# A change to a kernel

A Trainium2 kernel in raw Bass. Each change is traced through the code before it is run; then its result is given, and at the end why.

## The inputs

From the reference program:

~~~python
kernel_name = 'mk_vit_tower_d2_tok_img768_r4_566277'
~~~

The reference program's inputs, by name, type and shape:

~~~text
x: float32 [32, 3, 96, 96]
L0_tok_W: float32 [192, 768]
L0_tok_b: float32 [192]
L0_attn_W_q: float32 [192, 192]
L0_attn_W_k: float32 [192, 192]
L0_attn_W_v: float32 [192, 192]
L0_ffn_input_ids: int32 [1, 512]
L0_ffn_gate_w: float32 [192, 8]
L0_ffn_gate_bias: float32 [8]
L0_ffn_w1: float32 [8, 192, 768]
L0_ffn_w2: float32 [8, 768, 192]
L0_ffn_w3: float32 [8, 192, 768]
L0_ffn_w1s: float32 [192, 768]
L0_ffn_w2s: float32 [768, 192]
L0_ffn_w3s: float32 [192, 768]
L1_attn_Wq: float32 [192, 192]
L1_attn_Wk: float32 [192, 192]
L1_attn_Wv: float32 [192, 192]
L1_attn_Wu: float32 [192, 192]
L1_attn_Wg: float32 [36, 192]
L1_attn_Wo: float32 [192, 192]
L1_attn_prior_mu: float32 [1, 1, 12, 16]
L1_attn_prior_log_tau: float32 [1, 1, 12, 1]
L1_ffn_shared_gate: float32 [192, 384]
L1_ffn_shared_up: float32 [192, 384]
L1_ffn_shared_down: float32 [384, 192]
L1_ffn_routed_gate: float32 [3, 192, 384]
L1_ffn_routed_up: float32 [3, 192, 384]
L1_ffn_routed_down: float32 [3, 384, 192]
L1_ffn_router_w: float32 [192, 3]
L1_ffn_routing_bias: float32 [3]
~~~

## The kernel

This version passes the check below. Parts that the changes do not touch are left out, as marked.

~~~python
from contextlib import ExitStack
import concourse.bass as bass
from concourse import mybir
F32 = mybir.dt.float32
F32R = mybir.dt.float32r
I32 = mybir.dt.int32
ALU = mybir.AluOpType
ACT = mybir.ActivationFunctionType
AX = mybir.AxisListType
IMAGES, CHANNELS, SIDE, PATCH = 32, 3, 96, 16
SEQ = (SIDE // PATCH) ** 2
TOK = IMAGES * SEQ
D = 192
P = 128
TILES = TOK // P
CH = 3
CHW = TOK // CH
# ... lines 18 to 23 left out
HALF = D // 2
# ... lines 25 to 29 left out
E0, F0 = 8, 768
E1, F1 = 3, 384
E1P = 4
PICKS = 2
WT = 256
WORKS = (PICKS * TOK - E0) // WT + E0
SLOTS = WORKS * WT
FULL = -(-TOK // WT)
LIMIT = 10.0
SILU_LIMIT = 9.999546021312976
NWA = 3 * D + E0 + E1P
# ... lines 41 to 47 stand in the diff
C_ID = 0
C_MASK = C_ID + P
C_TRI = C_MASK + GW
C_COS = C_TRI + GW
C_SIN = C_COS + HD
C_T = C_SIN + HD
C_RT = C_T + 1
C_NRT = C_RT + 1
C_LOW = C_NRT + 1
C_BEFORE = C_LOW + E0 * E0
# ... lines 58 to 64 stand in the diff
R_MU = R_RB + E1P
R_TAU = R_MU + D
NROWS = R_TAU + HEADS
PAIRS = [(g, min(g + 2, GROUPS)) for g in range(0, GROUPS, 2)]
CHAIN = [("us", 0), ("us", 1), ("st", 0), ("us", 2), ("et", 0), ("us", 3), ("cum", 0), ("st", 1), ("us", 4),
# ... lines 70 to 74 left out
OUT_ORDER = [(k, n) for c in range(CH) for k, n in [("t", g) for g in range(*BATCHES[c])] +
             [("f", t) for t in range(3 * c, 3 * c + 3)]]
OUT_BANKS = [7] * 7 + [(6, 7)[i % 2] for i in range(7, 20)]
OUTPUT = [(k, n, OUT_BANKS[i], next((OUT_ORDER[j] for j in range(i - 1, -1, -1) if OUT_BANKS[j] == OUT_BANKS[i]),
                                    None)) for i, (k, n) in enumerate(OUT_ORDER)]
OUT_AT = {7: (0, 1, 2), 8: (3, 4, 5), 9: (6,)}
class Moe:
    def __init__(self, experts, width):
        self.works = experts + 1
        self.width = width
        self.fc = width // P
# ... lines 86 to 88 left out
class Steps:
    def __init__(self, eng, sem):
        self.eng, self.sem, self.n = eng, sem, 0
    def step(self, ins):
        ins.then_inc(self.sem, 1)
        self.n += 1
    def settle(self):
        self.eng.wait_ge(self.sem, self.n)
# ... lines 97 to 99 left out
def tower(nc, patches, tokw, consts, rows, wa, l1w, wo, moe0w, moe0d, moe1w, xs, ys, out):
    with ExitStack() as ctx:
        def sb(name, shape, dt=F32, scope=ctx):
            return scope.enter_context(nc.sbuf_tensor(name, shape, dt))
        def sem(name):
            return ctx.enter_context(nc.semaphore(name))
        bank = [ctx.enter_context(nc.psum_tensor(f"bank{i}", [P, 512], F32)) for i in range(8)]
        H = sb("H", [P, TILES, D])
        Y = sb("Y", [P, TILES, 256])
# ... lines 109 to 112 left out
        const = sb("const", [P, NCONST])
# ... lines 114 to 127 left out
        comb = sb("comb", [P, TILES, E0])
# ... lines 129 to 146 left out
        smx = sb("smx", [P, TILES])
        smn = sb("smn", [P, TILES])
        wpick = sb("wpick", [P, PICKS, TILES])
        idx = sb("idx", [P, PICKS, TILES], I32)
        eidf = sb("eidf", [P, WORKS])
        eid = sb("eid", [P, WORKS], I32)
        r1a, r1b = ExitStack(), ExitStack()
        W0 = []
        with r1a:
            for b in range(2):
                W0.append(dict(
                    stage=sb(f"stage{b}", [P, 4 * F0], F32, r1a),
                    h=sb(f"w0h{b}", [P, 2, F0], F32R, r1a), l=sb(f"w0l{b}", [P, 2, F0], F32R, r1a),
# ... lines 160 to 166 stand in the diff
            with ExitStack() as s:
                patch = sb("patch", [P, PATCH_K * TOK], F32, s)
                tokw_sb = sb("tokw_sb", [P, PATCH_K, D], F32, s)
            with ExitStack() as s:
# ... lines 171 to 179 left out
            with ExitStack() as s:
                A0 = dict(s=[sb(f"a0s{b}", [P, CHW], F32, s) for b in range(2)],
                          t=[sb(f"a0t{b}", [P, CHW], F32, s) for b in range(2)],
                          h=[sb(f"a0h{b}", [P, MOE0.fc, CHW], F32, s) for b in range(2)])
                G = sb("G", [P, TILES, PICKS, D], F32, s)
# ... lines 185 to 210 left out
        ld_patch = [sem(f"ld_patch{j}") for j in range(5)]
        ld_tokw, ld_const, ld_row, ld_wo = sem("ld_tokw"), sem("ld_const"), sem("ld_row"), sem("ld_wo")
        ld_stage = [sem(f"ld_stage{b}") for b in range(2)]
        ld_stage1 = [sem(f"ld_stage1{b}") for b in range(2)]
        pads = sem("pads")
        split_hi, split_lo = sem("split_hi"), sem("split_lo")
        tok_done = sem("tok_done")
        dve_step, pool_step = sem("dve_step"), sem("pool_step")
        ln_var, ln_sd, ln_y, ln_xt, ln_hi, ln_lo = (sem("ln_" + s) for s in ("var", "sd", "y", "xt", "hi", "lo"))
        proj_done = sem("proj_done")
        proj_out = sem("proj_out")
        a0_s, a0_shift, a0_exp, a0_p, a0_pt, a0_ptc, a0_o, a0_back = (
            sem("a0_" + s) for s in ("s", "shift", "exp", "p", "pt", "ptc", "o", "back"))
        a0_oc, a0_add = sem("a0_oc"), sem("a0_add")
        rt_z, rt_neg, rt_e, rt_u, rt_ln, rt_sp, rt_sc = (
            sem("rt_" + s) for s in ("z", "neg", "e", "u", "ln", "sp", "sc"))
        rt1_z, rt1_b, rt1_p = sem("rt1_z"), sem("rt1_b"), sem("rt1_p")
        r_own, r_sel, r_pos, r_idx, r_eid = (sem("r_" + s) for s in ("own", "sel", "pos", "idx", "eid"))
        zeroed, zero_set, scattered = sem("zeroed"), sem("zero_set"), sem("scattered")
        ld_w2 = [sem(f"ld_w2{b}") for b in range(2)]
# ... lines 231 to 237 stand in the diff
             "acc_done")))]
        (l1_proj, l1_out, l1_chain, l1_read, l1_s, l1_ex, l1_eg, l1_tau, l1_zero) = (
            sem("l1_" + s) for s in ("proj", "out", "chain", "read", "s", "ex", "eg", "tau", "zero"))
        (l1_ra, l1_rb, l1_rope, l1_sq, l1_n2, l1_nr, l1_ck, l1_qw, l1_kw, l1_T, l1_Tc, l1_A, l1_Am, l1_O, l1_Oc) = (
            sem("l1_" + s) for s in ("ra", "rb", "rope", "sq", "n2", "nr", "ck", "qw", "kw", "T", "Tc", "A", "Am",
                                     "O", "Oc"))
        (l1_mu, l1_cen, l1_csq, l1_var, l1_std, l1_hr, l1_on, l1_oT, l1_oTc, l1_f, l1_h) = (
            sem("l1_" + s) for s in ("mu", "cen", "csq", "var", "std", "hr", "on", "oT", "oTc", "f", "h"))
        stored = sem("stored")
        def terms(weights, wcols, xcols):
            wh, wl, w2 = weights
# ... lines 249 to 256 left out
        W1b = Y[0:GW].rearrange("p a b -> p (a b)")[:, 0:GROUPS * D].rearrange("p (g d) -> p g d", d=D)
# ... lines 258 to 260 left out
        def _(sp):
            sp.dma_start(tokw_sb[:], tokw).then_inc(ld_tokw, 16)
            for j, (t0, t1) in enumerate(PBLK):
                a, b = t0 * P * PATCH_K, t1 * P * PATCH_K
                sp.dma_start(patch[:, a:b], patches[:, a:b]).then_inc(ld_patch[j], 16)
                if j == 0:
                    sp.dma_start(row[:], rows).then_inc(ld_row, 16)
                    sp.dma_start(const[:], consts).then_inc(ld_const, 16)
            sp.dma_start(W0[0]["stage"][:, 0:2 * NWA], wa).then_inc(ld_stage[0], 16)
            sp.dma_start(W0[1]["stage"][:, 0:2 * QKVG], l1w).then_inc(ld_stage[1], 16)
            sp.dma_start(wo_sb[:], wo).then_inc(ld_wo, 16)
            S = moe_sems[0]
            sp.wait_ge(split_lo, 2)
            sp.dma_start(W0[0]["stage"][:], moe0w[0]).then_inc(ld_stage[0], 16)
# ... lines 275 to 281 stand in the diff
            experts = {}
            def load_weights(n):
                if n >= 2:
                    sp.wait_ge(S["w_lo"], 4 * (n - 1))
                experts[n] = sp.value_load(eid[0:1, n - 1:n], min_val=1, max_val=E0)
                sp.dma_start(W0[n % 2]["stage"][:], moe0w[bass.ds(experts[n], 1)].rearrange(
                    "e p c -> (e p) c")).then_inc(ld_stage[n % 2], 16)
            def load_down(n):
                if n >= 2:
                    sp.wait_ge(S["down_ready"], 9 + 2 * (n - 2))
                sp.dma_start(W0[n % 2]["down"].rearrange("p a b -> p (a b)"), moe0d[bass.ds(
                    experts[n], 1)].rearrange("e p c -> (e p) c")).then_inc(ld_w2[n % 2], 16)
# ... lines 294 to 302 stand in the diff
            sp.wait_ge(scattered, 16 * PICKS * TILES)
            load_rows(1)
            load_rows(2)
            for n in range(2, WORKS + 1):
                if n > 2:
                    load_rows(n)
# ... lines 309 to 314 stand in the diff
                    sp.wait_ge(moe_sems[1]["w_lo"], MOE1.pieces * (n - 1))
                sp.dma_start(W1[n % 2]["stage"][:], moe1w[n]).then_inc(ld_stage1[n % 2], 16)
            last = (MOE1.works - 1) * TILES
            for c in range(CH):
                sp.wait_ge(moe_sems[1]["acc_done"], last + 3 * (c + 1))
                sp.dma_start(out.rearrange("(t p) d -> p t d", p=P)[:, 3 * c:3 * c + 3, :],
                             H[:, 3 * c:3 * c + 3, :]).then_inc(stored, 16)
            sp.wait_ge(stored, 16 * CH)
        def moe_pe(pe, m, W, A, S, n, odd, first, between={}):
            FC = m.fc
            def gate_up(c):
                if first:
                    pe.wait_ge(ln_lo, 20 + 2 * c)
                if c == 0:
                    pe.wait_ge(S["w_lo"], n * m.pieces + m.pieces)
                for fc in range(FC):
                    par = ((3 * odd + c) * FC + fc) % 2
                    if not (first and c == 0 and fc < 2):
# ... lines 333 to 402 left out
        def moe_weights_pool(pool, m, W, S, n, odd, pieces=None):
            for i in range(m.pieces) if pieces is None else pieces:
                if i or n:
                    pool.wait_ge(S["w_lo"], n * m.pieces + i)
                pool.wait_ge(S["w_hi"], n * m.pieces + (i + 1))
                src, hi, dst = split_lo_piece(m, W, odd, i)
                nc.gpsimd.tensor_tensor(dst, src, hi.bitcast(F32), ALU.subtract).then_inc(S["w_lo"], 1)
        def moe_act(act, m, W, A, S, L, n, odd, first, last, n_pairs, between={}):
            FC = m.fc
            for c in range(CH):
                for fc in range(FC):
# ... lines 414 to 418 left out
                    nc.scalar.activation(A["s"][par][:], bank[par][:, 0:CHW], ACT.Silu).then_inc(S["silu_ready"], 1)
# ... lines 420 to 440 left out
        def moe_acc(dve, m, S, n, c, weight):
            for t in range(3):
# ... lines 443 to 447 left out
                else:
                    dve.wait_ge(S["acc_done"], n * 9 + (tile - 8))
                    nc.vector.scalar_tensor_tensor(
                        out=H[:, tile, :], in0=bank[4 + (9 * n + tile) % 4][:, 0:D], scalar=weight(tile),
                        in1=H[:, tile, :], op0=ALU.mult, op1=ALU.add).then_inc(S["acc_done"], 1)
        def moe_dve(dve, m, A, S, n, odd, first, weight, before, between={}):
            FC = m.fc
            for c in range(CH):
                for fc in range(FC):
# ... lines 457 to 462 left out
                    nc.vector.tensor_tensor(A["hf"][par][:], bank[2 + par][:, 0:CHW], A["s"][par][:],
                                            ALU.mult).then_inc(S["h_ready"], 1)
# ... lines 465 to 472 left out
        FC0 = MOE0.fc
        S0, S1 = moe_sems
# ... lines 475 to 487 left out
        def e_gate_up(pe, q, n, par, c, units=range(MOE0.fc)):
            width = WT if c is None else CHW
            if units[0] == 0:
                if c is None:
                    pe.wait_ge(x_lo, n)
                pe.wait_ge(S0["w_lo"], n * 4 + 4)
            for fc in units:
                if c is not None or (isinstance(n, int) and n == 1 and fc < 2):
                    if not (isinstance(q, int) and q == 0 and fc < 2):
                        pe.wait_ge(S0["silu_ready"], q * FC0 + (fc - 1))
                elif not (isinstance(n, int) and n == 1 and fc == 2):
                    pe.wait_ge(S0["h_ready"], q * FC0 + (fc - 2))
                if not (isinstance(q, int) and q == 0 and fc < 2):
                    pe.wait_ge(S0["clip_ready"], q * FC0 + (fc - 1))
# ... lines 502 to 506 left out
                last.then_inc(S0["gu_ready"], 1)
        def e_down(pe, q, qpar, n, par, shared, loaded):
            pe.wait_ge(S0["h_ready"], q * FC0 + FC0)
            pe.wait_ge(ld_w2[par], loaded)
            for t in range(3 if shared else 2):
                if shared:
                    d = 3 * q + t
                    if d >= 2:
                        pe.wait_ge(S0["acc_done"], d - 1)
                elif isinstance(n, int) and n == 1:
                    pe.wait_ge(S0["acc_done"], 8 + t)
                else:
                    pe.wait_ge(y_done, n * 2 + (t - 3))
# ... lines 520 to 523 left out
                last.then_inc(S0["down_ready"], 1)
        def e_bank(qpar, t, shared):
            return 4 + ((qpar + t) % 2 if shared else (1 + t) % 2)
        def e_rows(pe, n, par, loaded):
            pe.wait_ge(ld_x[par], loaded)
            if not (isinstance(n, int) and n == 1):
                pe.wait_ge(x_lo, n - 1)
# ... lines 531 to 534 left out
            last.then_inc(x_T, 1)
        def e_split_act(act, n, par, i, staged, q):
            if i == 0:
                act.wait_ge(ld_stage[par], staged)
                if q is not None:
                    act.wait_ge(S0["gu_ready"], q * FC0)
            mat, two = i // 2, i % 2
            nc.scalar.activation(W0[par]["t" if two else "h"][:, mat, :],
                                 W0[par]["stage"][:, (2 * mat + two) * F0:(2 * mat + two + 1) * F0],
                                 ACT.Copy).then_inc(S0["w_hi"], 1)
        def e_split_low(engine, eng, n, par):
            for i in range(4):
                eng.wait_ge(S0["w_hi"], n * 4 + (i + 1))
                if i or not isinstance(n, int) or n:
                    eng.wait_ge(S0["w_lo"], n * 4 + i)
                mat, two = i // 2, i % 2
                src = W0[par]["stage"][:, (2 * mat + two) * F0:(2 * mat + two + 1) * F0]
                if two:
                    dst = W0[par]["t"][64:P, mat, :]
                    ins = engine.tensor_tensor(dst, src[64:P], dst.bitcast(F32), ALU.subtract)
                else:
# ... lines 556 to 562 stand in the diff
                if not routed and not (isinstance(q, int) and q == 0 and fc < 2):
# ... lines 564 to 573 stand in the diff
                n, par, used = rows
                act.wait_ge(x_T, n)
# ... lines 576 to 585 stand in the diff
            for fc in range(FC0):
                dve.wait_ge(S0["gu_ready"], q * FC0 + (fc + 1))
                nc.vector.tensor_scalar(A0["t"][fc % 2][:, 0:width], bank[2 + fc % 2][:, 0:width], LIMIT, -LIMIT,
                                        ALU.min, ALU.max).then_inc(S0["clip_ready"], 1)
                dve.wait_ge(S0["silu_ready"], q * FC0 + (fc + 1))
                dve.wait_ge(S0["clip_ready"], q * FC0 + (fc + 1))
                nc.vector.scalar_tensor_tensor(out=A0["h"][qpar][:, fc, 0:width], in0=e_silu(fc, width, width == WT),
                                               scalar=SILU_LIMIT, in1=A0["t"][fc % 2][:, 0:width], op0=ALU.min,
                                               op1=ALU.mult).then_inc(S0["h_ready"], 1)
                if fc in between:
                    between[fc]()
            if rows is not None:
                n, par = rows
                dve.wait_ge(x_hi, n)
                nc.vector.tensor_tensor(XWl[par][:], bank[6][:], XWh[par][:].bitcast(F32),
                                        ALU.subtract).then_inc(x_lo, 1)
            if before is not None:
                before()
        def e_acc(dve, c):
            for t in range(3):
# ... lines 606 to 614 stand in the diff
        @block.tensor
        def _(pe):
            def transposes(k, c):
                if (k, c) == (0, 0):
                    pe.wait_ge(ld_const, 16)
                pe.wait_ge(ln_y, 3 * k + c + 1)
                t0, t1 = LN_TILES[k][c]
                for half in range(2):
                    for t in range(t0, t1):
                        last = nc.tensor.transpose(bank[LN_BANKS[k][c][half]][:, (t - t0) * P:(t - t0 + 1) * P],
                                                   Y[:, t, half * P:(half + 1) * P], ident)
                last.then_inc(ln_xt, 1)
# ... lines 627 to 644 left out
            def project_qk(b, j):
                g0, g1 = BATCHES[b]
                n = (g1 - g0) * GW
                for i in range(4):
                    a, dst = i * HALF, ring(j + i)
# ... lines 650 to 652 left out
            def project_v(b, j):
                for i, a in enumerate(range(*BATCHES[b], 2)):
                    dst = ring(j + i)
# ... lines 656 to 781 left out
            def chain(i):
                kind, j = CHAIN[i]
# ... lines 784 to 814 left out
            for g in range(GROUPS):
# ... lines 816 to 820 left out
                pe.wait_ge(ln_lo, 12 + 2 * -(-min((g + 1) * GW, TOK) // CHW) if g != 6 else 18)
# ... lines 822 to 866 left out
            def head_out(i):
                kind, n, b, used = OUTPUT[i]
# ... lines 869 to 923 left out
        def _(act):
            def deviations(k, c):
                act.wait_ge(ln_var, 3 * k + c + 1)
                tc = slice(*LN_TILES[k][c])
                nc.scalar.activation(sd[:, tc], ve[:, tc], ACT.Sqrt).then_inc(ln_sd, 1)
            def high(k, c):
                act.wait_ge(ln_xt, 3 * k + c + 1)
# ... lines 931 to 950 left out
            def exponents(b):
                g0, g1 = BATCHES[b]
                act.wait_ge(a0_shift, b + 1)
                nc.scalar.activation(Pm[:, g0:g1, :], Pm[:, g0:g1, :], ACT.Exp,
                                     scale=float(D) ** -0.5).then_inc(a0_exp, 1)
# ... lines 956 to 997 left out
            e_split_act(act, 0, 0, 3, 32, None)
# ... lines 999 to 1005 left out
            def last_high():
                high(1, 2)
            def softplus():
                act.wait_ge(rt_neg, 1)
                nc.scalar.activation(rt[1][:], rt[1][:], ACT.Exp).then_inc(rt_e, 1)
                act.wait_ge(rt_u, 1)
# ... lines 1012 to 1039 stand in the diff
                act.wait_ge(l1_proj, g + 1)
                for half in range(2):
                    nc.scalar.activation(QK[:, g, half * L1H:(half + 1) * L1H],
                                         bank[(2 * g + half) % 6][0:GW, 0:L1H], ACT.Copy).then_inc(l1_out, 1)
            def exps(b):
# ... lines 1045 to 1090 left out
            def out_copies(steps):
                for i in steps:
                    kind, g, b, _ = OUTPUT[i]
# ... lines 1094 to 1161 left out
        def _(pool):
            nc.gpsimd.memset(zero[:], 0.0).then_inc(zero_set, 1)
            for x in (X01h, X01l, X2h, X2l):
                nc.gpsimd.memset(x[:, TOK:XW].bitcast(F32), 0.0).then_inc(pads, 1)
            for s, (st, wh, wl, w2, n) in enumerate(((0, WAh, WAl, WA2, NWA), (1, L1h, L1l, L12, QKVG))):
                stage = W0[st]["stage"]
                pool.wait_ge(split_hi, 2 * s + 1)
                pool.wait_ge(*((split_lo, 2 * s) if s else (pads, 4)))
                nc.gpsimd.tensor_tensor(wl[:], stage[:, 0:n], wh[:].bitcast(F32), ALU.subtract).then_inc(split_lo, 1)
                pool.wait_ge(split_hi, 2 * s + 2)
                pool.wait_ge(split_lo, 2 * s + 1)
                nc.gpsimd.tensor_tensor(w2[64:P, :], stage[64:P, n:2 * n], w2[64:P, :].bitcast(F32),
# ... lines 1174 to 1204 stand in the diff
                g0, g1 = PAIRS[j]
                n, hh = g1 - g0, HD // 2
                pool.wait_ge(l1_out, 2 * g1)
                src = QK[:, g0:g1, 0:2 * D].rearrange("p g (h d) -> p g h d", d=HD)
                B4 = rotB[j % 2][:, 0:n, :].rearrange("p g (h d) -> p g h d", d=HD)
                for i in range(2):
                    a, b = i * hh, (1 - i) * hh
                    table = const[0:GW, C_SIN + a:C_SIN + a + hh].unsqueeze(1).unsqueeze(1)
                    nc.gpsimd.tensor_tensor(B4[:, :, :, a:a + hh], src[:, :, :, b:b + hh],
                                            table.to_broadcast([GW, n, 2 * HEADS, hh]), ALU.mult).then_inc(l1_rb, 1)
# ... lines 1215 to 1247 left out
            for g in range(GROUPS):
# ... lines 1249 to 1262 left out
                pool.wait_ge(S1["w_lo"], i + 1)
# ... lines 1264 to 1268 left out
        def _(dve):
            own = Steps(dve, dve_step)
            def statistics(k, c):
# ... lines 1272 to 1278 left out
                nc.vector.tensor_scalar(ve[:, t0:t1], mv[:, t0:t1, 1], EPS, None, ALU.add).then_inc(ln_var, 1)
            def normal(k, c):
# ... lines 1281 to 1287 left out
                nc.vector.tensor_copy(Y[:, t0:t1, D:256], Y[:, t0:t1, P:D]).then_inc(ln_y, 1)
# ... lines 1289 to 1307 left out
            def share(sc, E, comb_out, clip):
                rnk = rt[5][:, 0:TILES * E]
                own.link(nc.vector.scalar_tensor_tensor(out=rnk, in0=rnk, scalar=1.5, in1=sc, op0=ALU.is_lt,
                                                        op1=ALU.mult))
                own.link(nc.vector.tensor_reduce(rsum[0][:], rnk.rearrange("p (t e) -> p t e", e=E), AX.X, ALU.add))
                if clip:
                    own.link(nc.vector.tensor_scalar(rsum[0][:], rsum[0][:], 1e-6, None, ALU.max))
                own.link(nc.vector.reciprocal(rsum[1][:], rsum[0][:]))
                own.link(nc.vector.tensor_tensor(comb_out, rnk.rearrange("p (t e) -> p t e", e=E),
                                                 rsum[1][:].unsqueeze(2).to_broadcast([P, TILES, E]), ALU.mult))
# ... lines 1318 to 1337 left out
            def divide(b):
# ... lines 1339 to 1344 left out
                nc.vector.tensor_tensor(pm, pm, rr[:, g0:g1].unsqueeze(2).to_broadcast([GW, n, GW]),
                                        ALU.mult).then_inc(a0_p, 1)
# ... lines 1347 to 1388 left out
            z, e, u, l, sc = (rt[i][:] for i in range(5))
# ... lines 1390 to 1409 left out
            def choose():
# ... lines 1411 to 1413 left out
                for t in range(TILES):
                    ins = nc.vector.tensor_tensor(selsum[:, (t + 1) * E0:(t + 2) * E0], selsum[:, t * E0:(t + 1) * E0],
# ... lines 1416 to 1423 left out
            lower = const[:, C_LOW:C_LOW + E0 * E0].rearrange("p (e j) -> p e j", j=E0)
            def bases():
# ... lines 1426 to 1428 left out
                own.link(nc.vector.tensor_tensor(
                    k0, count[:].unsqueeze(2).to_broadcast([P, E0, FULL]),
                    const[:, C_FULL:C_FULL + FULL].unsqueeze(1).to_broadcast([P, E0, FULL]), ALU.is_gt))
                own.link(nc.vector.tensor_reduce(works[:], k0, AX.X, ALU.add))
                k1 = rk[1][:, 0:E0 * E0].rearrange("p (e j) -> p e j", j=E0)
                own.link(nc.vector.tensor_tensor(k1, lower, works[:].unsqueeze(1).to_broadcast(ee), ALU.mult))
                own.link(nc.vector.tensor_reduce(base[:], k1, AX.X, ALU.add))
                own.link(nc.vector.tensor_scalar(count[:], base[:], float(WT), 1.0, ALU.mult, ALU.add))
            def slots():
                own.link(nc.vector.tensor_tensor(te(slot[:]), te(bank[7][:, 0:TILES * E0]),
                                                 count[:].unsqueeze(1).to_broadcast([P, TILES, E0]), ALU.add))
                own.link(nc.vector.tensor_tensor(slot[:], slot[:], sel[:], ALU.mult))
                own.step(nc.vector.tensor_reduce(smx[:], te(slot[:]), AX.X, ALU.max))
# ... lines 1442 to 1447 stand in the diff
                own.link(nc.vector.tensor_tensor(works[:], works[:], base[:], ALU.add))
                k0 = rk[0][:, 0:WORKS * E0].rearrange("p (k e) -> p k e", e=E0)
                own.link(nc.vector.tensor_tensor(
                    k0, const[:, C_WORK:C_WORK + WORKS].unsqueeze(2).to_broadcast([P, WORKS, E0]),
                    works[:].unsqueeze(1).to_broadcast([P, WORKS, E0]), ALU.is_ge))
                own.link(nc.vector.tensor_reduce(eidf[:], k0, AX.X, ALU.add))
                nc.vector.tensor_scalar(eid[:], eidf[:], 1.0, float(E0), ALU.add, ALU.min).then_inc(r_eid, 1)
            def weights():
                own.link(nc.vector.tensor_tensor(te(rt[0][:]), te(slot[:]), smx[:].unsqueeze(2).to_broadcast(
                    [P, TILES, E0]), ALU.is_equal))
                own.link(nc.vector.tensor_tensor(te(rt[0][:]), te(rt[0][:]), comb[:], ALU.mult))
                own.step(nc.vector.tensor_reduce(wpick[:, 0, :], te(rt[0][:]), AX.X, ALU.add))
                own.link(nc.vector.tensor_tensor(te(rt[1][:]), comb[:], te(rt[0][:]), ALU.subtract))
# ... lines 1461 to 1464 left out
            e_dve(dve, 0, 0, CHW, None, None, None,
                  {1: lambda: low(1, 2), 2: scores, 3: lambda: compare(u, E0), 4: choose})
            e_dve(dve, 1, 1, CHW, None, None, lambda: e_acc(dve, 0), {1: placed, 2: experts})
            e_dve(dve, 2, 0, CHW, 3, None, lambda: e_acc(dve, 1))
            e_split_low(nc.vector, dve, 1, 1)
# ... lines 1470 to 1486 stand in the diff
            dve.wait_ge(l1_tau, 2)
            own.step(nc.vector.tensor_tensor(tmu[:].rearrange("p (h d) -> p h d", d=HD),
                                             row[0:GW, R_MU:R_MU + D].rearrange("p (h d) -> p h d", d=HD),
                                             tau[:].unsqueeze(2).to_broadcast([GW, HEADS, HD]), ALU.mult))
            own.link(nc.vector.tensor_scalar(tden[:], tau[:], t_col, None, ALU.add))
# ... lines 1492 to 1498 stand in the diff
                            out=H[:, t, :], in0=G[:, t, j, :], scalar=wpick[:, j, t:t + 1], in1=H[:, t, :],
                            op0=ALU.mult, op1=ALU.add))
                    own.settle()
            for c in range(CH):
# ... lines 1503 to 1508 left out
            def chain(i):
                kind, j = CHAIN[i]
                b = bank[CHAIN_BANK[i]]
                g0, g1 = (PAIRS if kind == "us" else BATCHES)[j]
                n = g1 - g0
                dve.wait_ge(l1_chain, i + 1)
                if kind == "us":
# ... lines 1516 to 1522 left out
                    nc.vector.tensor_tensor(ES[:, g0:g1, HEADS:2 * HEADS], UB[:, g0:g1],
                                            tden[:].unsqueeze(1).to_broadcast([GW, n, HEADS]),
                                            ALU.mult).then_inc(l1_s, 1)
# ... lines 1526 to 1535 left out
                else:
# ... lines 1537 to 1548 left out
                    nc.vector.tensor_tensor(ga, cum[:, :, HEADS:2 * HEADS], be, ALU.mult).then_inc(l1_read, 1)
# ... lines 1550 to 1552 left out
            def cosines(j):
# ... lines 1554 to 1557 left out
                nc.vector.tensor_tensor(gw(rotA[j % 2][:, 0:n, :]), gw(QK[:, g0:g1, 0:2 * D]),
                                        table.to_broadcast([GW, n, 2 * HEADS, HD]), ALU.mult).then_inc(l1_ra, 1)
# ... lines 1560 to 1564 left out
            def widen_queries(j):
# ... lines 1566 to 1576 left out
                nc.vector.tensor_tensor(CK[o][:, 1, 0:n, :], ES[:, g0:g1, HEADS:2 * HEADS],
                                        rn[o][:, 0:n, HEADS:2 * HEADS], ALU.mult).then_inc(l1_ck, 1)
# ... lines 1579 to 1586 left out
                for i in range(3):
                    ins = nc.vector.tensor_tensor(
# ... lines 1589 to 1594 left out
            def masks(g):
                if g >= 2:
                    dve.wait_ge(l1_O, g - 1)
                for k in range(3):
                    dve.wait_ge(l1_A, 3 * g + k + 1)
                    nc.vector.tensor_tensor(
                        AT[g % 2][:, 4 * k:4 * k + 4, :], bank[3 + k][0:GW, 0:4 * GW].rearrange(
                            "p (h q) -> p h q", q=GW),
                        tri.unsqueeze(1).to_broadcast([GW, 4, GW]), ALU.mult).then_inc(l1_Am, 1)
            def head_means(b):
# ... lines 1605 to 1607 left out
                nc.vector.tensor_scalar(HM[:, g0:g1], HM[:, g0:g1], 1.0 / HD, None, ALU.mult).then_inc(l1_mu, 1)
# ... lines 1609 to 1618 left out
            def add_outputs(steps):
                for i in steps:
                    kind, t, b, _ = OUTPUT[i]
# ... lines 1622 to 1696 left out
def kernel(**inputs):
# ... lines 1698 to 1706 left out
    x = np.concatenate([x[:, :, j:min(j + 2 * P, TOK)].reshape(P, -1) for j in range(0, TOK, 2 * P)], axis=1)
    tokw = a["L0_tok_W"].T.reshape(PATCH_K, P, D).transpose(1, 0, 2)
    consts = np.zeros((P, NCONST), np.float32)
    consts[:, C_ID:C_ID + P] = np.eye(P)
    i = np.arange(GW)
    same = (i[:, None] // SEQ) == (i[None, :] // SEQ)
    consts[:GW, C_MASK:C_MASK + GW] = np.where(same, 0.0, -1e30)
    consts[:GW, C_TRI:C_TRI + GW] = same & (i[:, None] <= i[None, :])
    inv = np.float32(1.0) / np.float32(10000.0) ** (np.arange(0, HD, 2, dtype=np.float32) / np.float32(HD))
    ang = (i % SEQ).astype(np.float32)[:, None] * inv[None, :]
    consts[:GW, C_COS:C_COS + HD] = np.repeat(np.cos(ang), 2, axis=1)
    consts[:GW, C_SIN:C_SIN + HD] = np.repeat(np.sin(ang), 2, axis=1) * np.where(np.arange(HD) < HD // 2, -1, 1)
    t = (i % SEQ + 1).astype(np.float32)
    consts[:GW, C_T], consts[:GW, C_RT], consts[:GW, C_NRT] = t, 1 / t, -1 / t
    e = np.arange(E0)
    consts[:, C_LOW:C_LOW + E0 * E0] = (e[None, :] < e[:, None]).astype(np.float32).reshape(1, -1)
    p = np.arange(P)
    consts[:, C_BEFORE:C_BEFORE + P] = p[:, None] < p[None, :]
# ... lines 1725 to 1730 stand in the diff
    wa = two(np.concatenate([a["L0_attn_W_q"], a["L0_attn_W_k"], a["L0_attn_W_v"], a["L0_ffn_gate_w"],
                             a["L1_ffn_router_w"], np.zeros((D, 1), np.float32)], axis=1))
    wg = a["L1_attn_Wg"].reshape(HEADS, 3, D)
    l1w = two(np.concatenate([a["L1_attn_Wq"].T, a["L1_attn_Wk"].T, a["L1_attn_Wu"].T, a["L1_attn_Wv"].T,
                              wg[:, 0].T, wg[:, 1].T], axis=1))
    wo = a["L1_attn_Wo"].T.reshape(2, HALF, D).transpose(1, 0, 2)
    def expert(gate, up, down, m):
        return np.concatenate([two(gate), two(up), down.reshape(m.fc, P, D).transpose(1, 0, 2).reshape(P, -1)], axis=1)
# ... lines 1739 to 1742 left out
             for j in range(E1)]
    arrays = {"patches": x, "tokw": tokw, "consts": consts, "rows": rows, "wa": wa, "l1w": l1w, "wo": wo,
              "moe0w": np.stack(moe0)[:, :, :4 * F0], "moe0d": np.stack(moe0)[:, :, 4 * F0:], "moe1w": np.stack(moe1)}
    arrays = {k: np.ascontiguousarray(v, dtype=np.float32) for k, v in arrays.items()}
# ... lines 1747 to 1754 stand in the diff
~~~

## The check

Each version is built for the chip and then run in the instruction-level simulator with its race detector on. The run must end, and the outputs must be finite and agree with the reference within bounds. A version can fail by a data race, a semaphore race, a deadlock, NaN or inf, wrong values, a read of memory that it has not written, or a refusal by the build. The simulator fills memory that was never written with NaN and refuses most reads of bytes that still belong to an earlier tile.

## Change 1, to the kernel above

~~~diff
--- before.py
+++ after.py
@@ -41,7 +41,10 @@
 EPS = 1e-5
 LN_TILES = (((0, 4), (4, 7), (7, 9)),) + (((0, 3), (3, 6), (6, 9)),) * 3
 LN_BANKS = (((5, 6), (7, 0), (1, 4)), ((4, 5), (4, 5), (7, 4)), ((0, 1), (6, 7), (0, 1)), ((4, 5), (4, 5), (7, 6)))
-ZW = 1536
+MARK = 2
+XW1 = D + MARK
+SPARE = 2 * WT
+ZW = SLOTS // P * XW1 // 4
 RING = (5, 6, 2)
 S_BANK, PT_BANK, PV_BANK = (3, 7, 0), (1, 1, 0), ((3, 4), (7, 1), (2, 6))
 BACK = ((0, 2, 3), (2, 3, 4), (3, 5, 7), (5, 6, 1), (6, 8, 6), (8, 9, 3))
@@ -58,7 +61,10 @@
 C_ONE = C_BEFORE + P
 C_FULL = C_ONE + P
 C_WORK = C_FULL + FULL
-NCONST = C_WORK + WORKS
+C_TOKEN = C_WORK + WORKS
+C_SLOT = C_TOKEN + TILES
+C_SPARE = C_SLOT + WT // P
+NCONST = C_SPARE + 2 * WT // P
 R_TOKB = 0
 R_GB = R_TOKB + D
 R_RB = R_GB + E0
@@ -160,7 +166,10 @@
                     t=sb(f"w0t{b}", [P, 2, F0], F32R, r1a), down=sb(f"w0d{b}", [P, MOE0.fc, D], F32, r1a)))
             with ExitStack() as s:
                 zero = sb("zero", [P, ZW], F32, s)
-            XR = [sb(f"XR{b}", [P, WT // P, 256], F32, r1a) for b in range(2)]
+            XR = [sb(f"XR{b}", [P, WT // P, 256 + MARK], F32, r1a) for b in range(2)]
+            home = [sb(f"home{b}", [P, WT // P], I32, r1a) for b in range(4)]
+            here = sb("here", [P, WT // P], F32, r1a)
+            first = sb("first", [P, WT // P], F32, r1a)
             XWh = [sb(f"XWh{b}", [P, 2 * WT], F32R, r1a) for b in range(2)]
             XWl = [sb(f"XWl{b}", [P, 2 * WT], F32R, r1a) for b in range(2)]
             YO = [sb(f"YO{b}", [P, WT // P, D], F32, r1a) for b in range(2)]
@@ -231,7 +240,8 @@
         ld_x = [sem(f"ld_x{b}") for b in range(2)]
         st_y = [sem(f"st_y{b}") for b in range(2)]
         ld_g = [sem(f"ld_g{c}") for c in range(CH)]
-        x_T, x_hi, x_lo, y_done = (sem(s) for s in ("x_T", "x_hi", "x_lo", "y_done"))
+        x_T, x_hi, x_lo, x_home, y_done = (sem(s) for s in ("x_T", "x_hi", "x_lo", "x_home", "y_done"))
+        marked, here_set, first_set = (sem(s) for s in ("marked", "here_set", "first_set"))
         moe_sems = [{k: sem(f"moe{m}_{k}") for k in names} for m, names in enumerate((
             ("w_hi", "w_lo", "gu_ready", "silu_ready", "clip_ready", "h_ready", "down_ready", "acc_done"),
             ("w_hi", "w_lo", "gu_ready", "silu_ready", "h_ready", "hh_ready", "hl_ready", "down_ready",
@@ -275,7 +285,7 @@
             sp.dma_start(W0[0]["down"].rearrange("p a b -> p (a b)"), moe0d[0]).then_inc(ld_w2[0], 16)
             sp.wait_ge(zero_set, 1)
             xz = xs.rearrange("(p j) d -> p (j d)", p=P)
-            for j in range(SLOTS // P * D // ZW):
+            for j in range(4):
                 sp.dma_start(xz[:, j * ZW:(j + 1) * ZW], zero[:]).then_inc(zeroed, 16)
             sp.wait_ge(split_lo, 4)
             sp.wait_ge(r_eid, 1)
@@ -294,9 +304,10 @@
             def load_rows(n):
                 if n >= 3:
                     sp.wait_ge(x_T, n - 2)
+                    sp.wait_ge(x_home, n - 2)
                 rows = xs[(n - 1) * WT:n * WT, :].rearrange("(a p) d -> p a d", p=P)
-                sp.dma_start(XR[n % 2][:, :, 0:D], rows).then_inc(ld_x[n % 2], 16)
-                sp.dma_start(XR[n % 2][:, :, D:256], rows[:, :, P:D]).then_inc(ld_x[n % 2], 16)
+                sp.dma_start(XR[n % 2][:, :, 0:D], rows[:, :, 0:D]).then_inc(ld_x[n % 2], 16)
+                sp.dma_start(XR[n % 2][:, :, D:256 + MARK], rows[:, :, P:XW1]).then_inc(ld_x[n % 2], 16)
             load_weights(1)
             load_down(1)
             load_weights(2)
@@ -309,6 +320,13 @@
                 if n < WORKS:
                     load_weights(n + 1)
                 load_down(n)
+            for par in range(2):
+                sp.wait_ge(st_y[par], 16 * WORKS)
+            for c in range(CH):
+                for j in range(PICKS):
+                    a = SPARE + j * TOK + c * CHW
+                    sp.dma_start(G[:, 3 * c:3 * c + 3, j, :], ys[a:a + CHW, :].rearrange(
+                        "(t p) d -> p t d", p=P)).then_inc(ld_g[c], 16)
             sp.wait_ge(ln_var, 3 * CH)
             for n in range(MOE1.works):
                 if n >= 2:
@@ -556,7 +574,7 @@
                     ins = engine.tensor_tensor(W0[par]["l"][:, mat, :], src, W0[par]["h"][:, mat, :].bitcast(F32),
                                                ALU.subtract)
                 ins.then_inc(S0["w_lo"], 1)
-        def e_act(act, q, width, following, rows, store, between={}):
+        def e_act(act, q, width, following, rows, between={}):
             routed = width == WT
             for fc in range(FC0):
                 act.wait_ge(S0["gu_ready"], q * FC0 + (fc + 1))
@@ -564,10 +582,8 @@
                     act.wait_ge(S0["h_ready"], q * FC0 + (fc - 1))
                 nc.scalar.activation(e_silu(fc, width, routed), bank[gate_bank(fc, routed)][:, 0:width],
                                      ACT.Silu).then_inc(S0["silu_ready"], 1)
-                if following is not None and 1 <= fc <= 4:
-                    e_split_act(act, *following[:2], fc - 1, *following[2:])
-                if store is not None and fc == 5:
-                    e_store(act, *store)
+                if following is not None and fc < 4:
+                    e_split_act(act, *following[:2], fc, *following[2:])
                 if fc in between:
                     between[fc]()
             if rows is not None:
@@ -576,10 +592,6 @@
                 if used is not None:
                     act.wait_ge(S0["gu_ready"], used)
                 nc.scalar.activation(XWh[par][:], bank[6][:], ACT.Copy).then_inc(x_hi, 1)
-        def e_store(act, n, par):
-            act.wait_ge(y_done, n * 2)
-            dst = ys[bass.ds(n - 1, 1)] if not isinstance(n, int) else ys[n - 1:n]
-            act.dma_start(dst.rearrange("w (a p) d -> p (w a) d", p=P), YO[par][:]).then_inc(st_y[par], 16)
         def e_dve(dve, q, qpar, width, freed, rows, before, between={}):
             if freed is not None:
                 dve.wait_ge(S0["down_ready"], freed)
@@ -606,9 +618,20 @@
                 dve.wait_ge(S0["down_ready"], 3 * c + t + 1)
                 nc.vector.tensor_tensor(H[:, 3 * c + t, :], bank[e_bank(c % 2, t, True)][:, 0:D], H[:, 3 * c + t, :],
                                         ALU.add).then_inc(S0["acc_done"], 1)
-        def e_copy(dve, n, par, stored_):
-            if stored_ is not None:
-                dve.wait_ge(st_y[par], stored_)
+        def e_home(dve, n, par):
+            dve.wait_ge(x_lo, n)
+            dve.wait_ge(here_set, n)
+            nc.vector.tensor_tensor(first[:], XR[par][:, :, 257], here[:], ALU.is_equal).then_inc(first_set, 1)
+            dve.wait_ge(first_set, 2 * n - 1)
+            nc.vector.tensor_scalar(here[:], here[:], float(WT), None, ALU.add).then_inc(here_set, 1)
+            nc.vector.scalar_tensor_tensor(out=first[:], in0=first[:], scalar=-float(TOK), in1=XR[par][:, :, 256],
+                                           op0=ALU.mult, op1=ALU.add).then_inc(first_set, 1)
+            dve.wait_ge(first_set, 2 * n)
+            nc.vector.tensor_tensor(home[n % 4][:], first[:], const[:, C_SPARE + par * 2:C_SPARE + par * 2 + 2],
+                                    ALU.max).then_inc(x_home, 1)
+        def e_copy(dve, n, par):
+            if n > 2:
+                dve.wait_ge(st_y[par], 32 * ((n - 1) // 2))
             for t in range(WT // P):
                 dve.wait_ge(S0["down_ready"], n * 2 + (8 + t))
                 nc.vector.tensor_copy(YO[par][:, t, :], bank[e_bank(0, t, False)][:, 0:D]).then_inc(y_done, 1)
@@ -1012,28 +1035,23 @@
                 nc.scalar.activation(rt[3][:], rt[2][:], ACT.Ln).then_inc(rt_ln, 1)
                 act.wait_ge(rt_sp, 1)
                 nc.scalar.activation(rt[4][:], rt[3][:], ACT.Sqrt).then_inc(rt_sc, 1)
-            e_act(act, 0, CHW, None, None, None, {1: last_high, 2: softplus})
-            e_act(act, 1, CHW, None, None, None)
-            e_act(act, 2, CHW, None, None, None)
+            e_act(act, 0, CHW, None, None, {1: last_high, 2: softplus})
+            e_act(act, 1, CHW, None, None)
+            e_act(act, 2, CHW, None, None)
             for n in (1, 2):
                 for i in range(4):
                     e_split_act(act, n, n % 2, i, 16 * n + 16, None if n == 1 else 2)
             act.wait_ge(x_T, 1)
             nc.scalar.activation(XWh[1][:], bank[6][:], ACT.Copy).then_inc(x_hi, 1)
-            e_act(act, 3, WT, None, (2, 0, None), None)
-            e_act(act, 4, WT, (3, 1, 48, 4), (3, 1, 24), None)
-            e_act(act, 5, WT, (4, 0, 64, 5), (4, 0, 30), (1, 1))
-            e_act(act, 6, WT, (5, 1, 64, 6), (5, 1, 36), (2, 0))
+            e_act(act, 3, WT, None, (2, 0, None))
+            e_act(act, 4, WT, (3, 1, 48, 4), (3, 1, 24))
+            e_act(act, 5, WT, (4, 0, 64, 5), (4, 0, 30))
+            e_act(act, 6, WT, (5, 1, 64, 6), (5, 1, 36))
             with act.Fori(0, (WORKS - 6) // 2, 1) as i:
-                e_act(act, i * 2 + 7, WT, (i * 2 + 6, 0, i * 16 + 80, i * 2 + 7), (i * 2 + 6, 0, i * 12 + 42),
-                      (i * 2 + 3, 1))
-                e_act(act, i * 2 + 8, WT, (i * 2 + 7, 1, i * 16 + 80, i * 2 + 8), (i * 2 + 7, 1, i * 12 + 48),
-                      (i * 2 + 4, 0))
-            e_act(act, WORKS + 1, WT, (WORKS, 0, 8 * WORKS + 32, WORKS + 1), (WORKS, 0, FC0 * (WORKS + 1)),
-                  (WORKS - 3, 1))
-            e_act(act, WORKS + 2, WT, None, None, (WORKS - 2, 0))
-            e_store(act, WORKS - 1, 1)
-            e_store(act, WORKS, 0)
+                e_act(act, i * 2 + 7, WT, (i * 2 + 6, 0, i * 16 + 80, i * 2 + 7), (i * 2 + 6, 0, i * 12 + 42))
+                e_act(act, i * 2 + 8, WT, (i * 2 + 7, 1, i * 16 + 80, i * 2 + 8), (i * 2 + 7, 1, i * 12 + 48))
+            e_act(act, WORKS + 1, WT, (WORKS, 0, 8 * WORKS + 32, WORKS + 1), (WORKS, 0, FC0 * (WORKS + 1)))
+            e_act(act, WORKS + 2, WT, None, None)
             act.wait_ge(l1_tau, 1)
             nc.scalar.activation(tau[:], tau[:], ACT.Exp).then_inc(l1_tau, 1)
             def project(g):
@@ -1174,31 +1192,37 @@
                                         ALU.subtract).then_inc(split_lo, 1)
             pool.wait_ge(split_lo, 4)
             e_split_low(nc.gpsimd, pool, 0, 0)
-            pool.wait_ge(zeroed, 16 * (SLOTS // P * D // ZW))
+            pool.wait_ge(zeroed, 16 * 4)
+            pool.wait_ge(ln_xt, 6)
+            nc.gpsimd.tensor_copy(Y[:, :, D], const[:, C_TOKEN:C_TOKEN + TILES]).then_inc(marked, 1)
+            pool.wait_ge(marked, 1)
             pool.wait_ge(r_idx, 1)
             pool.wait_ge(S0["w_lo"], 4)
             for t in range(TILES):
                 for j in range(PICKS):
                     nc.gpsimd.indirect_dma_start(
                         out=xs, out_offset=bass.IndirectOffsetOnAxis(ap=idx[:, j, t:t + 1], axis=0),
-                        in_=Y[:, t, 0:D], in_offset=None).then_inc(scattered, 16)
+                        in_=Y[:, t, 0:XW1], in_offset=None).then_inc(scattered, 16)
             pool.wait_ge(scattered, 16 * PICKS * TILES)
             e_split_low(nc.gpsimd, pool, 2, 0)
-            with pool.Fori(0, (WORKS - 4) // 2, 1) as i:
-                e_split_low(nc.gpsimd, pool, i * 2 + 3, 1)
-                e_split_low(nc.gpsimd, pool, i * 2 + 4, 0)
-            e_split_low(nc.gpsimd, pool, WORKS - 1, 1)
-            e_split_low(nc.gpsimd, pool, WORKS, 0)
+            def send_home(n, par):
+                pool.wait_ge(x_home, n)
+                for t in range(WT // P):
+                    pool.wait_ge(y_done, n * 2 + (t - 1))
+                    nc.gpsimd.indirect_dma_start(
+                        out=ys, out_offset=bass.IndirectOffsetOnAxis(ap=home[n % 4][:, t:t + 1], axis=0),
+                        in_=YO[par][:, t, :], in_offset=None).then_inc(st_y[par], 16)
+            for n in range(3, WORKS + 1):
+                if n > 4:
+                    pool.wait_ge(st_y[n % 2], 16 * (n - 4 + n % 2))
+                e_split_low(nc.gpsimd, pool, n, n % 2)
+                pool.wait_ge(S0["w_lo"], 4 * n + 4)
+                if n > 3:
+                    send_home(n - 3, 1 - n % 2)
+            for n in range(WORKS - 2, WORKS + 1):
+                send_home(n, n % 2)
             for par in range(2):
-                pool.wait_ge(st_y[par], 8 * WORKS)
-            for t in range(TILES):
-                for j in range(PICKS):
-                    nc.gpsimd.indirect_dma_start(
-                        out=G[:, t, j, :], out_offset=None, in_=ys.rearrange("w s d -> (w s) d"),
-                        in_offset=bass.IndirectOffsetOnAxis(ap=idx[:, j, t:t + 1], axis=0)).then_inc(ld_g[t // 3], 16)
-            for c in range(CH):
-                pool.wait_ge(ld_g[c], 16 * PICKS * 3)
-            pool.wait_ge(ln_var, 3 * CH)
+                pool.wait_ge(st_y[par], 16 * WORKS)
             nc.gpsimd.memset(qkw[:].rearrange("p a b c h d -> p (a b c h) d")[:, :, 3 * HD:SLOT], 0.0).then_inc(l1_zero, 1)
             pool.wait_ge(l1_zero, 1)
             def rotate(j):
@@ -1442,6 +1466,7 @@
                 own.link(nc.vector.tensor_reduce(smn[:], te(slot[:]), AX.X, ALU.add))
                 own.link(nc.vector.tensor_tensor(smn[:], smn[:], smx[:], ALU.subtract))
                 own.step(nc.vector.tensor_scalar(idx[:, 0, :], smx[:], -1.0, None, ALU.add))
+                own.step(nc.vector.tensor_copy(Y[:, :, D + 1], smx[:]))
                 own.settle()
                 nc.vector.tensor_scalar(idx[:, 1, :], smn[:], -1.0, None, ALU.add).then_inc(r_idx, 1)
             def experts():
@@ -1470,17 +1495,20 @@
             e_acc(dve, 2)
             dve.wait_ge(x_hi, 1)
             nc.vector.tensor_tensor(XWl[1][:], bank[6][:], XWh[1][:].bitcast(F32), ALU.subtract).then_inc(x_lo, 1)
-            e_dve(dve, 3, 1, WT, 6, (2, 0), None)
-            e_dve(dve, 4, 0, WT, 9, (3, 1), lambda: e_copy(dve, 1, 1, None),
-                  {1: lambda: share(sc, E0, comb[:], True), 3: weights})
-            e_dve(dve, 5, 1, WT, 11, (4, 0), lambda: e_copy(dve, 2, 0, None))
-            e_dve(dve, 6, 0, WT, 13, (5, 1), lambda: e_copy(dve, 3, 1, 16))
-            with dve.Fori(0, (WORKS - 6) // 2, 1) as i:
-                e_dve(dve, i * 2 + 7, 1, WT, i * 4 + 15, (i * 2 + 6, 0), lambda: e_copy(dve, i * 2 + 4, 0, i * 16 + 16))
-                e_dve(dve, i * 2 + 8, 0, WT, i * 4 + 17, (i * 2 + 7, 1), lambda: e_copy(dve, i * 2 + 5, 1, i * 16 + 32))
-            e_dve(dve, WORKS + 1, 1, WT, 2 * WORKS + 3, (WORKS, 0), lambda: e_copy(dve, WORKS - 2, 0, 8 * WORKS - 32))
-            e_dve(dve, WORKS + 2, 0, WT, 2 * WORKS + 5, None, lambda: e_copy(dve, WORKS - 1, 1, 8 * WORKS - 16))
-            e_copy(dve, WORKS, 0, 8 * WORKS - 16)
+            nc.vector.tensor_copy(here[:], const[:, C_SLOT:C_SLOT + WT // P]).then_inc(here_set, 1)
+            e_dve(dve, 3, 1, WT, 6, (2, 0), None, {4: lambda: e_home(dve, 1, 1)})
+            e_dve(dve, 4, 0, WT, 9, (3, 1), lambda: e_copy(dve, 1, 1),
+                  {1: lambda: share(sc, E0, comb[:], True), 3: weights, 5: lambda: e_home(dve, 2, 0)})
+            e_dve(dve, 5, 1, WT, 11, (4, 0), lambda: e_copy(dve, 2, 0), {4: lambda: e_home(dve, 3, 1)})
+            e_dve(dve, 6, 0, WT, 13, (5, 1), lambda: e_copy(dve, 3, 1), {4: lambda: e_home(dve, 4, 0)})
+            for n in range(5, WORKS - 1):
+                e_dve(dve, n + 2, n % 2, WT, 2 * n + 5, (n + 1, 1 - n % 2), lambda: e_copy(dve, n - 1, 1 - n % 2),
+                      {4: lambda: e_home(dve, n, n % 2)})
+            e_dve(dve, WORKS + 1, 1, WT, 2 * WORKS + 3, (WORKS, 0), lambda: e_copy(dve, WORKS - 2, 0),
+                  {4: lambda: e_home(dve, WORKS - 1, 1)})
+            e_dve(dve, WORKS + 2, 0, WT, 2 * WORKS + 5, None, lambda: e_copy(dve, WORKS - 1, 1),
+                  {4: lambda: e_home(dve, WORKS, 0)})
+            e_copy(dve, WORKS, 0)
             t_col, inv_t, neg_inv_t = (const[0:GW, c:c + 1] for c in (C_T, C_RT, C_NRT))
             nc.vector.tensor_scalar(tau[:], row[0:GW, R_TAU:R_TAU + HEADS], -50.0, 30.0, ALU.max,
                                     ALU.min).then_inc(l1_tau, 1)
@@ -1492,7 +1520,7 @@
             own.link(nc.vector.reciprocal(tau[:], tden[:]))
             own.link(nc.vector.tensor_scalar(tden[:], tau[:], -1.0 / float(HD) ** 0.5, None, ALU.mult))
             def mixture(c):
-                dve.wait_ge(ld_g[c], 16 * PICKS * 3)
+                dve.wait_ge(ld_g[c], 16 * PICKS)
                 for j in range(PICKS):
                     for t in range(3 * c, 3 * c + 3):
                         own.step(nc.vector.scalar_tensor_tensor(
@@ -1725,6 +1753,10 @@
     consts[:, C_ONE:C_ONE + P] = 1.0
     consts[:, C_FULL:C_FULL + FULL] = WT * np.arange(FULL)
     consts[:, C_WORK:C_WORK + WORKS] = np.arange(WORKS)
+    token = P * np.arange(TILES)[None, :] + p[:, None]
+    consts[:, C_TOKEN:C_TOKEN + TILES] = SPARE + TOK + token
+    consts[:, C_SPARE:C_SPARE + 2 * WT // P] = P * np.arange(2 * WT // P)[None, :] + p[:, None]
+    consts[:, C_SLOT:C_SLOT + WT // P] = 1 + P * np.arange(WT // P)[None, :] + p[:, None]
     vec = np.concatenate([a["L0_tok_b"], a["L0_ffn_gate_bias"], a["L1_ffn_routing_bias"], np.zeros(1, np.float32),
                           a["L1_attn_prior_mu"].reshape(-1), a["L1_attn_prior_log_tau"].reshape(-1)])
     rows = np.broadcast_to(vec[None, :], (P, NROWS))
@@ -1747,8 +1779,8 @@
     nc = bacc.Bacc("TRN2", target_bir_lowering=False, num_devices=1)
     args = [nc.dram_tensor(k, v.shape, F32, kind="ExternalInput").ap() for k, v in arrays.items()]
     out = nc.dram_tensor("out", (TOK, D), F32, kind="ExternalOutput").ap()
-    xs = nc.dram_tensor("slots_in", (SLOTS, D), F32, kind="Internal").ap()
-    ys = nc.dram_tensor("slots_out", (WORKS, WT, D), F32, kind="Internal").ap()
+    xs = nc.dram_tensor("slots_in", (SLOTS, XW1), F32, kind="Internal").ap()
+    ys = nc.dram_tensor("picks_out", (SPARE + PICKS * TOK, D), F32, kind="Internal").ap()
     tower(nc, *args, xs, ys, out)
     got = run(nc, [arrays], core_ids=[0]).results[0]["out"]
     return got.reshape(IMAGES, SEQ, D)
~~~

### Trace

1. Hunks in order.
 - Sizes: `MARK`, `XW1 = D + MARK`, `SPARE = 2 * WT`, a new `ZW`.
 - Constants: `C_TOKEN`, `C_SLOT`, `C_SPARE`.
 - SBUF: wider `XR`; new `home[4]`, `here`, `first`.
 - Semaphores: `x_home`, `marked`, `here_set`, `first_set`.
 - SP: zeroing loop, `load_rows` with an `x_home` wait, and the `G` loads.
 - ACT: `e_store` is gone, weight splits move to `fc` 0..3.
 - DVE: `e_home`, a new `e_copy` wait, an unrolled loop, `Y[:, :, D + 1]` written, `ld_g` target 32.
 - Pool: `Y[:, :, D]` written, wider scatter, `send_home`, and the gathers plus the `ld_g` and `ln_var` waits removed.
 - DRAM: `xs` is (SLOTS, XW1), `ys` is (SPARE + 2*TOK, D).

2. Sizes. TOK = 1152, TILES = 9, WORKS = 2296//256 + 8 = 16, SLOTS = 4096, XW1 = 194. ZW = 32*194/4 = 1552, and four pieces give 6208 = 32*194, so `xs` is zeroed completely. Pool waits 64. `ys` has 512 + 2304 = 2816 rows. The constant slices have 9, 2 and 4 columns, matching their uses and fills.

3. Marks in Y. Could they spoil the transposes, which read columns 128:256? Pool waits `ln_xt` 6, the count after all three chunks of k = 0 and k = 1, then writes column 192. DVE writes column 193 from `smx` inside `slots`. An earlier linked instruction has already consumed `smx`. The printed calls put `low(1, 2)` in `e_dve(0)`. Its body is left out, but the name and chain (ln_xt, ln_hi, ln_lo) put it after the transposes. `own.settle()` follows the column-193 copy before `r_idx`, and Pool waits `marked` and `r_idx` before scattering `Y[:, t, 0:XW1]`. Every scattered byte is written.

4. XR layout. The first load fills 0:192. The second fills 192:258 from row columns 128:194, which is 66 columns on both sides. Column 256 is then row column 192 (token mark) and 257 is row column 193 (slot mark). The duplicate 192:256 is as before.

5. Values in `e_home`. `here` for work n is 1 + 128a + p + 256(n-1). `idx[:, 0]` is `smx` - 1, so the mark equals `here` exactly in a first-pick slot. A first pick gives 512+1152+token-1152 = 512+token; a second gives 1664+token. An empty slot holds zeros: the comparison gives 0, and max with C_SPARE gives a row in 0..511. Real rows are at least 512, so the max leaves them alone. Indices within one DMA are distinct. The DMA page of the Trainium skill requires unique destinations within an indirect scatter, and this meets it. All values are far below 2^24.

6. DVE dependencies in `e_home`. `here_set` is 1 after the initial copy. n = 1: the comparison waits 1 and makes `first_set` 1; the update of `here` and the in-place `first` both follow wait 1; `first_set` 2 precedes the write of `home[1]`. n = 16: waits are here 16, first 31, first 32. The Trainium skill warns that DVE read-after-write needs a semaphore; each such pair has one here. The next write of `first` follows several later DVE waits on a FIFO engine.

7. Is XR loaded and still intact? `x_lo` n follows `x_hi`, `x_T` and PE's `ld_x` wait, so DVE reads after the load. SP reloads slot n%2 only after `x_home` n-2, and that increment lies after both mark reads.

8. `zero` leaves its scope before XR, so `here` and `home` may share its bytes. Could the initial copy into `here` overwrite a zeroing source? The preceding `dve.wait_ge(x_hi, 1)` follows x_T 1, the row load, `scattered`, and Pool's `zeroed` 64. The DMAs have finished.

9. `st_y` counts. Each work adds 32. `e_copy(3)` waits 32 on parity 1 (work 1); `e_copy(9)` waits 128 (works 1,3,5,7); `e_copy(16)` waits 224 (works 2..14). Work n+2 cannot be sent before `y_done` of its copy, which follows that wait, so no later increment can stand in for an earlier one. This also orders repeated writes to the same spare rows and protects YO.

10. `home[n % 4]`. `e_home(5)` in `e_dve(7)` overwrites work 1's indices. `e_copy(3)`, at the end of `e_dve(6)`, has waited for work 1's two sends. In general `e_copy(n-2)` waits st of n-4 before `e_home(n)`. Four buffers suffice.

11. Pool loop. n = 4 splits, then sends 1. n = 5 waits parity 1 at 32, splits 5, sends 2. n = 7 waits 64 for works 1 and 3, sent at trips 4 and 6. n = 16 waits 192 for 2..12; work 12 was sent at trip 15. The tail sends 14, 15, 16: `e_copy(16)` needs 14, already issued when work 15 is waited on. `y_done` targets 2n-1 and 2n match the copies.

12. New cycle through SP? `load_rows(3)` waits `x_home` 1, made at fc 4 of `e_dve(3)`; that needs gate-up of work 1, whose weights and rows were requested before. `load_weights(5)` sits behind `x_home` 2, made in `e_dve(4)`; ACT needs it in `e_act(6)`. Pool's send 1 needs split 4, done in `e_act(5)`, and DVE needs it in `e_dve(6)`. Each dependency points back. PE's exact row placement is left out.

13. ACT splits one unit earlier. Do they overwrite weights in use? `act.wait_ge(S0["gu_ready"], q * FC0)` is unchanged: work 3 waits 24, after work 1's last gate-up. The stage waits are unchanged as well.

14. DVE unroll: n = 5 gives `e_dve(7, 1, ..., 15, (6, 0))` with copy 4; n = 14 gives `e_dve(16, 0, ..., 33, (15, 1))` with copy 13. These equal the old trips. The lambdas are called inside `e_dve`, before n changes.

15. Loads of G. SP waits 16*16 = 256 on each parity, the full 8*32. Six loads follow, two per c, and `mixture(c)` waits 32. Rows 512+j*1152+c*384 match the homes, and every pick row was sent.

16. Removed Pool waits. Pool now reaches the `qkw` memset after both `st_y` totals, without `ld_g` or `ln_var` 9. Does `qkw` share bytes with `G`, which SP still loads and DVE still reads? By then all W0, XR and A0 work has ended through `y_done`, and the sends' reads of YO through `st_y`; only G remains live. G lies after about 86 KiB of r1a plus 24 KiB of A0. The declaration of `qkw` is among left-out lines, so overlap is neither shown nor excluded.

17. Weighing. No count, value or order in the printed code fails. The riskiest new access is the reuse of `home`, closed by `dve.wait_ge(st_y[par], 32 * ((n - 1) // 2))`. The remaining exposure is a race between the earlier `qkw` memset and G, resting on unseen placement. The forecast is a pass, with a data race as the main alternative.

Verdict before the run: it passes the check (chance of passing: 66 in 100).

### Result

The version passed the check.

## Why change 1 passed

A near version failed with a data race:

~~~text
RaceCondition: Single-core race (core 0)
WRITE(picks_out) without proper synchronization with prior op WRITE(picks_out) that updates st_y1 to 48, but this WRITE only waited on st_y1 >= 32. Both are SDMA packets (numbered per (queue, engine) ring, over the whole run, in the order their producers registered them): prior is packets on SWDGE queue 0 (qPoolDynamic) engines 8,9,10,11,12,13,14,15 (#22 on engine 0); current is packets on SWDGE queue 0 (qPoolDynamic) engines 0,1,2,3,4,5,6,7,8,9,10,11,12,13,14,15 (#23 on engine 0): the two DMAs spray these bytes over their engines differently (or the simulator does not know which engine moves  [cut]
[cut]
~~~

From that version to this one:

~~~diff
--- before.py
+++ after.py
@@ -44,4 +44,5 @@
 MARK = 2
 XW1 = D + MARK
+SPARE = 2 * WT
 ZW = SLOTS // P * XW1 // 4
 RING = (5, 6, 2)
@@ -63,5 +64,6 @@
 C_TOKEN = C_WORK + WORKS
 C_SLOT = C_TOKEN + TILES
-NCONST = C_SLOT + WT // P
+C_SPARE = C_SLOT + WT // P
+NCONST = C_SPARE + 2 * WT // P
 R_TOKB = 0
 R_GB = R_TOKB + D
@@ -323,5 +325,5 @@
             for c in range(CH):
                 for j in range(PICKS):
-                    a = 1 + j * TOK + c * CHW
+                    a = SPARE + j * TOK + c * CHW
                     sp.dma_start(G[:, 3 * c:3 * c + 3, j, :], ys[a:a + CHW, :].rearrange(
                         "(t p) d -> p t d", p=P)).then_inc(ld_g[c], 16)
@@ -621,8 +623,11 @@
             dve.wait_ge(here_set, n)
             nc.vector.tensor_tensor(first[:], XR[par][:, :, 257], here[:], ALU.is_equal).then_inc(first_set, 1)
-            dve.wait_ge(first_set, n)
+            dve.wait_ge(first_set, 2 * n - 1)
             nc.vector.tensor_scalar(here[:], here[:], float(WT), None, ALU.add).then_inc(here_set, 1)
-            nc.vector.scalar_tensor_tensor(out=home[n % 4][:], in0=first[:], scalar=-float(TOK), in1=XR[par][:, :, 256],
-                                           op0=ALU.mult, op1=ALU.add).then_inc(x_home, 1)
+            nc.vector.scalar_tensor_tensor(out=first[:], in0=first[:], scalar=-float(TOK), in1=XR[par][:, :, 256],
+                                           op0=ALU.mult, op1=ALU.add).then_inc(first_set, 1)
+            dve.wait_ge(first_set, 2 * n)
+            nc.vector.tensor_tensor(home[n % 4][:], first[:], const[:, C_SPARE + par * 2:C_SPARE + par * 2 + 2],
+                                    ALU.max).then_inc(x_home, 1)
         def e_copy(dve, n, par):
             if n > 2:
@@ -1750,5 +1755,6 @@
     consts[:, C_WORK:C_WORK + WORKS] = np.arange(WORKS)
     token = P * np.arange(TILES)[None, :] + p[:, None]
-    consts[:, C_TOKEN:C_TOKEN + TILES] = 1 + TOK + token
+    consts[:, C_TOKEN:C_TOKEN + TILES] = SPARE + TOK + token
+    consts[:, C_SPARE:C_SPARE + 2 * WT // P] = P * np.arange(2 * WT // P)[None, :] + p[:, None]
     consts[:, C_SLOT:C_SLOT + WT // P] = 1 + P * np.arange(WT // P)[None, :] + p[:, None]
     vec = np.concatenate([a["L0_tok_b"], a["L0_ffn_gate_bias"], a["L1_ffn_routing_bias"], np.zeros(1, np.float32),
@@ -1775,5 +1781,5 @@
     out = nc.dram_tensor("out", (TOK, D), F32, kind="ExternalOutput").ap()
     xs = nc.dram_tensor("slots_in", (SLOTS, XW1), F32, kind="Internal").ap()
-    ys = nc.dram_tensor("picks_out", (1 + PICKS * TOK, D), F32, kind="Internal").ap()
+    ys = nc.dram_tensor("picks_out", (SPARE + PICKS * TOK, D), F32, kind="Internal").ap()
     tower(nc, *args, xs, ys, out)
     got = run(nc, [arrays], core_ids=[0]).results[0]["out"]
~~~

The weak place is where empty slots go. A slot that no token filled carries zero marks from the `zero` fill, so its computed home is 0. In the near version `home` took that value directly, and all empty slots of every work wrote row 0 of `ys`, both within one indirect DMA and across DMAs in flight together. The message shows the second kind: a write to `picks_out` that waited only `st_y1 >= 32` met the prior write that brings `st_y1` to 48. On parity 1 those are likely the two halves of work 3, since work 1 accounts for 32.

Pool puts no wait on `st_y` between a work's two sends, so rows must differ. Here `ALU.max` with `const[:, C_SPARE + par * 2:C_SPARE + par * 2 + 2]` gives each empty slot of two consecutive works its own row in 0..511, and `SPARE` moves real rows to 512 and up. The same spare row returns only at work n+2, whose send needs `y_done` from its own `e_copy`, which waited `32 * ((n - 1) // 2)` with that copy's `n`, the full count of earlier same-parity sends. The rule is on a skill page: scatter indices must be unique within one DMA, and sharing a queue does not order the writes of two DMAs, while a wait for the full completion count does.

On a chip. No chip run of this version is shown, and a pass in the simulator leaves that open.

The trace in hindsight. The forecast was right. Step 5 spoke only of uniqueness within one DMA; between a work's two sends the disjointness comes from the column in `C_SPARE`, and between neighbouring works from `par * 2`, which the trace did not spell out. One number in step 16 is off: the printed `r1a` buffers come to about 86,100 bytes, which is 84 KiB and not 86, and nothing rests on it. Recounted: 4096 slots, `ZW` 1552, 2816 rows, 256 per parity, 32 per `ld_g`. Step 3 relied on the left-out body of `low`, step 12 on left-out row placement, step 16 on the undeclared place of `qkw`; the pass settles step 16's doubt for the simulator only.

To carry over. When a scatter sends unused entries to a dump row, check that every entry in DMAs that can be in flight together has its own row, and that a full-count wait precedes each row's reuse.
